# A change to a kernel

A Trainium2 kernel in raw Bass. Each change is traced through the code before it is run; then its result is given, and at the end why.

## The inputs

From the reference program:

~~~python
kernel_name = 'mk_prb_d1_jaxref_r4_9d6eb3'
_drawn_inputs = setup_inputs
def setup_inputs(seed: int=0):
    np.random.seed(seed)
    _w = jnp.asarray
    def _L0_attn_setup():
        import jax, jax.numpy as jnp
        import numpy as np
        N_HEAD = 16
        MA_K = 0.02
        LEAKY_SLOPE = 0.02
        NEG_INF = -1000000000.0
        def _heads(t, H):
            B, T, C = t.shape
            return t.reshape(B, T, H, C // H).transpose(0, 2, 1, 3)
        key = jax.random.key(seed)
        k1, k2, k3, k4 = jax.random.split(key, 4)
        B, T, C = (2, 512, 256)
        x = jax.random.normal(k1, (B, T, C), dtype=jnp.float32)
        s = 1.0 / np.sqrt(C)
        W_attn = jax.random.normal(k2, (C, 2 * C), dtype=jnp.float32) * s
        W_k2 = jax.random.normal(k3, (C, C), dtype=jnp.float32) * s
        W_proj = jax.random.normal(k4, (C, C), dtype=jnp.float32) * s
        return {'x': x, 'W_attn': W_attn, 'W_k2': W_k2, 'W_proj': W_proj}
    _L0_attn_in = _L0_attn_setup()
    def _L0_ffn_setup():
        import jax, jax.numpy as jnp
        import numpy as np
        DIM = 256
        def _reference_tuple_inner(x, W_r, W_k, W_v, mu_r, mu_k):
            B, T, C = x.shape
            x_prev = jnp.concatenate([jnp.zeros((B, 1, C), x.dtype), x[:, :-1, :]], axis=1)
            xr = mu_r * x + (1.0 - mu_r) * x_prev
            xk = mu_k * x + (1.0 - mu_k) * x_prev
            r = jax.nn.sigmoid(jnp.einsum('btc,dc->btd', xr, W_r))
            k = jnp.einsum('btc,dc->btd', xk, W_k)
            k_act = jnp.square(jax.nn.relu(k))
            out = r * jnp.einsum('btc,dc->btd', k_act, W_v)
            new_state = x[:, -1, :]
            return (out, new_state)
        key = jax.random.key(seed)
        ks = jax.random.split(key, 6)
        B, T, C = (8, 512, DIM)
        x = jax.random.normal(ks[0], (B, T, C), dtype=jnp.float32)
        s = 1.0 / np.sqrt(C)
        W_r = jax.random.uniform(ks[1], (C, C), jnp.float32, -s, s)
        W_k = jax.random.uniform(ks[2], (C, C), jnp.float32, -s, s)
        W_v = jax.random.uniform(ks[3], (C, C), jnp.float32, -s, s)
        mu_r = jax.random.uniform(ks[4], (C,), jnp.float32)
        mu_k = jax.random.uniform(ks[5], (C,), jnp.float32)
        return {'x': x, 'W_r': W_r, 'W_k': W_k, 'W_v': W_v, 'mu_r': mu_r, 'mu_k': mu_k}
    _L0_ffn_in = _L0_ffn_setup()
    _d = {'L0_attn_x': _L0_attn_in['x'], 'L0_attn_W_attn': _L0_attn_in['W_attn'], 'L0_attn_W_k2': _L0_attn_in['W_k2'], 'L0_attn_W_proj': _L0_attn_in['W_proj'], 'L0_ffn_W_r': _L0_ffn_in['W_r'], 'L0_ffn_W_k': _L0_ffn_in['W_k'], 'L0_ffn_W_v': _L0_ffn_in['W_v'], 'L0_ffn_mu_r': _L0_ffn_in['mu_r'], 'L0_ffn_mu_k': _L0_ffn_in['mu_k']}
    _x0 = _d['L0_attn_x']
    _d['L0_attn_x'] = jax.random.normal(jax.random.fold_in(jax.random.key(seed), 1), (4, 2048, 256), dtype=_x0.dtype)
    del _x0
    return _d
def setup_inputs(seed=0):
    import zlib
    import numpy as np
    out = dict(_drawn_inputs(seed))
    spreads = {}
    factors = {'L0_attn_W_k2': 64.0,
     'L0_ffn_W_r': 8.0,
     'L0_ffn_W_k': 8.0,
     'L0_ffn_W_v': 8.0,
     'L0_ffn_mu_r': 8.0,
     'L0_ffn_mu_k': 8.0,
     'L0_attn_W_attn': 8.0,
     'L0_attn_W_proj': 6.532}
    for name, (base, spread) in spreads.items():
        noise = np.random.default_rng([zlib.crc32(name.encode()), seed]).standard_normal(out[name].shape)
        drawn = base * np.exp(spread * noise) if base else spread * noise
        out[name] = jnp.asarray(drawn.astype(out[name].dtype))
    for name, factor in factors.items():
        out[name] = (out[name] * factor).astype(out[name].dtype)
    return out
~~~

## The kernel

This version passes the check below. Parts that the changes do not touch are left out, as marked.

~~~python
import concourse.bass as bass
from concourse import mybir
from contextlib import ExitStack
FP32 = mybir.dt.float32
BF16 = mybir.dt.bfloat16
ALU = mybir.AluOpType
ACT = mybir.ActivationFunctionType
AX = mybir.AxisListType
B, T, C = 4, 2048, 256
H = 16
D = C // H
P = 128
CB = C // P
CH = 512
NTILE = B * T // P
TPC = CH // P
CPB = T // CH
TPB = T // P
QH = 4
QPB = H // QH
NQ = B * QPB
PAD = 32
# ... lines 23 to 30 left out
START = 16
def at(i, count=1):
    return slice(i, i + count) if isinstance(i, int) else bass.ds(i, count)
class Scratch:
    def __init__(self, nc):
        def dram(name, shape, dt):
            return nc.dram_tensor(name, shape, dt, kind="Internal").ap()
        self.xn = dram("xn_scratch", [B * T + 1, C], FP32)
# ... lines 39 to 41 left out
        self.qa = dram("qa_scratch", [B, CB, P, T], FP32)
        self.ka = dram("ka_scratch", [B * T, C], FP32)
        self.res = dram("res_scratch", [B * T, C], FP32)
        self.y = dram("y_scratch", [NQ, P, T], FP32)
def project_stage(nc, ap, scr):
    with ExitStack() as ctx:
        def sb(name, shape, dt=FP32):
            return ctx.enter_context(nc.sbuf_tensor(name, shape, dt))
        def sem(name):
            return ctx.enter_context(nc.semaphore(name))
# ... lines 52 to 67 left out
        ident = sb("p_ident", [P, P])
        xn = [sb(f"xn{i}", [P, TPC, C]) for i in range(2)]
# ... lines 70 to 77 left out
        ka = sb("ka", [P, TPC, C])
# ... lines 79 to 81 left out
        res = sb("res", [P, TPC, C])
        bank = [ctx.enter_context(nc.psum_tensor(f"pbank{i}", [P, CH], FP32)) for i in range(8)]
        x_loaded = [sem(f"x_loaded{b}") for b in range(B)]
        w_loaded = sem("w_loaded")
        consts = sem("p_consts")
        zeroed = sem("p_zeroed")
# ... lines 88 to 95 left out
        def loop_sem(name):
            loop_sems.append(sem(name))
            return loop_sems[-1]
# ... lines 99 to 128 left out
        gate = sem("p_gate")
        NC = B * CPB
        x_rows = ap["x"].rearrange("b (n p) c -> p (b n) c", p=P)
        with nc.Block() as block:
            @block.sync
            def _(sp):
                for s in loop_sems:
                    sp.sem_inc(s, START)
                for b in range(B):
                    sp.dma_start(x_all[:, TPB * b:TPB * (b + 1), :],
                                 x_rows[:, TPB * b:TPB * (b + 1), :]).then_inc(x_loaded[b], 16)
                sp.wait_ge(zeroed, 1)
                sp.dma_start(scr.xn[B * T:B * T + 1, :], zrow[:, :]).then_inc(tail_stored, 16)
                sp.wait_ge(tail_stored, 16)
            @block.gpsimd
            def _(pool):
                nc.gpsimd.memset(zrow[:, :], 0.0).then_inc(zeroed, 1)
                nc.gpsimd.memset(ident[:, :], 0.0).then_inc(consts, 1)
                nc.gpsimd.memset(eps[:, :], EPS).then_inc(consts, 1)
                for i in range(2):
                    nc.gpsimd.memset(vpad[i][:, :, :, :], 0.0).then_inc(consts, 1)
                pool.wait_ge(consts, 4)
                nc.gpsimd.affine_select(out=ident[:, :], in_=ident[:, :], compare_op=ALU.not_equal, fill=1.0,
                                        base=0, pattern=[[-1, P]], channel_multiplier=1).then_inc(consts, 1)
                for i in range(2):
                    nc.gpsimd.memset(vpad[i][:, :, :, D:D + 1], 1.0).then_inc(consts, 1)
            @block.scalar
            def _(act):
                act.dma_start(w_attn[:, :, :], ap["w_attn"].rearrange("(k p) n -> p k n", p=P)).then_inc(w_loaded, 16)
                act.dma_start(w_k2[:, :, :], ap["w_k2"].rearrange("(k p) n -> p k n", p=P)).then_inc(w_loaded, 16)
                for i, name in enumerate(("w_r", "w_k", "w_v")):
                    act.dma_start(w_ffn[i][:, :, :],
                                  ap[name].rearrange("(k p) n -> p k n", p=P)).then_inc(w_loaded, 16)
                with nc.allow_non_contiguous_dma(reason="256 mixing weights, one per partition"):
                    for i, name in enumerate(("mu_r", "mu_k")):
                        act.dma_start(mu[:, i, :], ap[name].rearrange("(k p) -> p k", p=P)).then_inc(w_loaded, 16)
# ... lines 165 to 170 left out
                act.wait_ge(consts, 5)
                nc.scalar.activation(std[:, :], mv[:, :, 1], ACT.Sqrt, bias=eps[:, :]).then_inc(std_done, 1)
                act.wait_ge(w_loaded, 16 * 7)
            @block.tensor
            def _(pe):
                pe.wait_ge(w_loaded, 16 * 7)
                pe.wait_ge(consts, 5)
                for i in range(3):
                    for k in range(CB):
                        for m in range(CB):
                            last = nc.tensor.transpose(bank[CB * i + k][:, P * m:P * (m + 1)],
                                                       w_ffn[i][:, m, P * k:P * (k + 1)], ident[:, :])
                        last.then_inc(wt_done, 1)
            @block.vector
            def _(dve):
# ... lines 186 to 193 left out
                nc.vector.tensor_scalar(var[:, :], mv[:, :, 1], EPS, None, ALU.add).then_inc(chain, 1)
# ... lines 195 to 197 left out
                nc.vector.tensor_tensor(t1[:, :], inv[:, :], inv[:, :], ALU.mult).then_inc(chain, 1)
                dve.wait_ge(chain, 3)
                nc.vector.tensor_tensor(t2[:, :], t1[:, :], var[:, :], ALU.mult).then_inc(chain, 1)
                dve.wait_ge(chain, 4)
                nc.vector.tensor_scalar(t1[:, :], t2[:, :], -0.5, 1.5, ALU.mult, ALU.add).then_inc(chain, 1)
                dve.wait_ge(chain, 5)
                nc.vector.tensor_tensor(rstd[:, :], t1[:, :], inv[:, :], ALU.mult).then_inc(chain, 1)
                dve.wait_ge(chain, 6)
        with nc.Block() as block:
            @block.vector
            def _(dve):
                def normalise(c, tile0):
                    for j in range(TPC):
                        i = at(tile0 + j)
                        nc.vector.tensor_scalar(xn[c % 2][:, j, :], x_all[:, i, :].rearrange("p a c -> p (a c)"),
                                                mv[:, i, 0:1].rearrange("p a c -> p (a c)"), rstd[:, i],
                                                ALU.subtract, ALU.mult).then_inc(xn_done, 1)
                def batch(b, last):
                    for c in range(CPB):
# ... lines 217 to 225 left out
                        nc.vector.tensor_tensor(diff[:, :, :], cur[:, :, 1:CH + 1], cur[:, :, 0:CH],
                                                ALU.subtract).then_inc(diff_done, 1)
                        dve.wait_ge(diff_done, START + n + 1)
                        for use, dst, free in ((1, xk, kt_done), (0, xr, r_done)):
                            dve.wait_ge(free, START + n * 2)
                            for k in range(CB):
                                nc.vector.scalar_tensor_tensor(
                                    out=dst[:, k, :], in0=diff[:, k, :], scalar=mu[:, use, k:k + 1],
                                    in1=cur[:, k, 0:CH], op0=ALU.mult, op1=ALU.add).then_inc(mixed, 1)
                        for m in range(4):
# ... lines 236 to 239 left out
                            nc.vector.tensor_tensor(rest[m % 2][:, :], bank[2 + m][:, :], part[:, m, 0, :],
                                                    ALU.subtract).then_inc(rest_done, 1)
# ... lines 242 to 251 left out
                        for u in range(2):
                            dve.wait_ge(v_done, START + n * 2 + u + 1)
                            dve.wait_ge(gate_done, START + n * 2 + u + 1)
                            gate = rgate[:, 2 * u:2 * u + 2, :].rearrange("p a c -> p (a c)")
                            out = res[:, 2 * u:2 * u + 2, :].rearrange("p a c -> p (a c)")
                            nc.vector.tensor_tensor(out, bank[4 + u][:, :], gate, ALU.mult).then_inc(rv_done, 1)
                            dve.wait_ge(rv_done, START + n * 2 + u + 1)
                            nc.vector.tensor_tensor(
                                out, out, x_all[:, at(n * TPC + 2 * u, 2), :].rearrange("p a c -> p (a c)"),
                                ALU.add).then_inc(res_done, 1)
# ... lines 262 to 266 left out
            def _(pe):
# ... lines 268 to 326 left out
            def _(act):
# ... lines 328 to 367 left out
            def _(pool):
                with pool.Fori(0, B) as b:
                    for c in range(CPB):
                        n = b * CPB + c
                        pool.wait_ge(xn_done, START + n * TPC + TPC)
                        pool.wait_ge(v_stored[c % 2], START + (b * 2 + c // 2) * 16 * QPB)
                        pool.sem_inc(gate, 1)
# ... lines 375 to 378 left out
                        for m in range(4):
                            pool.wait_ge(rest_done, START + n * 4 + m + 1)
                            pool.sem_inc(gate, 1)
                            nc.gpsimd.tensor_copy(part[:, m, 1, :], rest[m % 2][:, :]).then_inc(mid_done, 1)
                            pool.wait_ge(mid_done, START + n * 4 + m + 1)
                            nc.gpsimd.tensor_tensor(part[:, m, 2, :], rest[m % 2][:, :], part[:, m, 1, :],
                                                    ALU.subtract).then_inc(low_done, 1)
                        pool.wait_ge(v_done, START + n * 2)
                        for m in range(CB):
                            pool.wait_ge(relu_done, START + n * 2 + m + 1)
                            nc.gpsimd.tensor_tensor(kact[:, m, :], krelu[:, m, :], krelu[:, m, :],
                                                    ALU.mult).then_inc(kact_done, 1)
            @block.sync
            def _(sp):
                def rows(dram, n):
                    return dram[at(n * CH, CH), :].rearrange("(j p) c -> p j c", p=P)
                with sp.Fori(0, B) as b:
                    for c in range(CPB):
# ... lines 397 to 399 left out
                        sp.dma_start(rows(scr.xn, n), xn[c % 2][:, :, :]).then_inc(xn_stored[c % 2], 16)
# ... lines 401 to 416 left out
                        sp.dma_start(rows(scr.ka, n), ka[:, :, :]).then_inc(ka_stored, 16)
                        sp.wait_ge(res_done, START + n * 2 + 2)
                        sp.dma_start(rows(scr.res, n), res[:, :, :]).then_inc(res_stored, 16)
                for i in range(2):
                    sp.wait_ge(xn_stored[i], START + NC // 2 * 16)
                    sp.wait_ge(v_stored[i], START + NC // 2 * 16 * QPB)
# ... lines 423 to 426 left out
def attention_stage(nc, scr):
    NK = T // P
    BUFS = 3
# ... lines 430 to 441 left out
    def width(u):
        i, _, seg = u
# ... lines 444 to 451 left out
    with ExitStack() as ctx:
        def sb(name, shape, dt=FP32):
            return ctx.enter_context(nc.sbuf_tensor(name, shape, dt))
        def sem(name):
            return ctx.enter_context(nc.semaphore(name))
# ... lines 457 to 466 left out
        ident = sb("a_ident", [P, P], BF16)
# ... lines 468 to 472 left out
        consts = sem("a_consts")
        loop_sems = []
        def loop_sem(name):
            loop_sems.append(sem(name))
            return loop_sems[-1]
        q_loaded = [loop_sem(f"q_loaded{i}") for i in range(BUFS)]
        v_loaded = [loop_sem(f"v_loaded{i}") for i in range(BUFS)]
        m_loaded = [loop_sem(f"m_loaded{i}") for i in range(BUFS)]
# ... lines 481 to 487 left out
        gate = sem("a_gate")
        y_stored = [loop_sem(f"y_stored{i}") for i in range(2)]
        with nc.Block() as block:
            @block.sync
            def _(sp):
                for s in loop_sems:
                    sp.sem_inc(s, START)
            @block.vector
            def _(dve):
                nc.vector.memset(pmax[:, :, :], -3.0e38).then_inc(consts, 1)
                for i in range(BUFS):
                    nc.vector.memset(kst[i][SR:MR, :, :], 1.0).then_inc(consts, 1)
            @block.gpsimd
            def _(pool):
                nc.gpsimd.memset(ident[:, :], 0.0).then_inc(consts, 1)
                nc.gpsimd.memset(mask_kq[:, :], 0.0).then_inc(consts, 1)
                nc.gpsimd.memset(mask_qk[:, :], 0.0).then_inc(consts, 1)
                pool.wait_ge(consts, BUFS + 4)
                nc.gpsimd.affine_select(out=ident[:, :], in_=ident[:, :], compare_op=ALU.not_equal, fill=1.0,
                                        base=0, pattern=[[-1, P]], channel_multiplier=1).then_inc(consts, 1)
                nc.gpsimd.affine_select(out=mask_kq[:, :], in_=mask_kq[:, :], compare_op=ALU.is_ge, fill=MASKED,
                                        base=0, pattern=[[1, P]], channel_multiplier=-1).then_inc(consts, 1)
                nc.gpsimd.affine_select(out=mask_qk[:, :], in_=mask_qk[:, :], compare_op=ALU.is_ge, fill=MASKED,
                                        base=0, pattern=[[-1, P]], channel_multiplier=1).then_inc(consts, 1)
# ... lines 512 to 519 left out
        with nc.Block() as block:
            @block.sync
            def _(sp):
                def load(n, buf):
                    for i, part in enumerate(Q_PARTS):
                        sp.dma_start(qst[buf][D * i:D * (i + 1), :, :],
                                     scr.q[at(n), part, :, :].rearrange("a (h d) t -> d (a h) t", d=D)
                                     ).then_inc(q_loaded[buf], 16)
                    for i, part in enumerate(K_PARTS):
                        sp.dma_start(kst[buf][D * i:D * (i + 1), :, :],
                                     scr.k[at(n), part, :, :].rearrange("a (h d) t -> d (a h) t", d=D)
                                     ).then_inc(q_loaded[buf], 16)
                    for i in range(VQ):
                        some = slice(NK // VQ * i, NK // VQ * (i + 1))
                        sp.dma_start(val[buf][:, some, :],
                                     scr.v[at(n), :, :].rearrange("a (j p) w -> p (a j) w", p=P)[:, some, :]
                                     ).then_inc(v_loaded[buf], 16)
                def store(n, c):
                    sp.wait_ge(acc_copied, START + (n - 1) * CPB + c + 1)
                    sp.dma_start(scr.y[at(n - 1), :, CH * c:CH * (c + 1)].rearrange("a p t -> (a p) t"),
                                 yt[c % 2][:, :]).then_inc(y_stored[c % 2], 16)
                def rows(n, buf):
                    sp.wait_ge(peak_read, START + n * NU + NU)
                    for i in range(NS):
                        sp.dma_start(qst[buf][SR + i:SR + i + 1, :, :].rearrange("a h (i t) -> a (h i) t", t=P),
                                     mrow[:, i, :]).then_inc(m_loaded[buf], 16)
                def step(r, s, more):
                    n = r * BUFS + s
                    sp.wait_ge(pv_done, START + (n - 1) * NB)
                    if more:
                        load(n + 1, (s + 1) % BUFS)
                    for c in range(CPB - 1):
                        store(n, c)
                    rows(n, s % BUFS)
                    store(n, CPB - 1)
# ... lines 555 to 567 left out
            def _(pe):
# ... lines 569 to 580 left out
                def turn(r, s):
# ... lines 582 to 585 left out
                    pe.sem_inc(gate, 1)
# ... lines 587 to 619 left out
                def step(r, s, peaks, main):
# ... lines 621 to 627 left out
                    pe.wait_ge(m_loaded[(s - 1) % BUFS], START + 16 * NS * filled(r, s - 1))
# ... lines 629 to 644 left out
                pe.wait_ge(consts, BUFS + 7)
                steps(pe, step)
            @block.scalar
            def _(act):
                def step(r, s, peaks, main):
                    if not main:
                        return
                    m = r * BUFS + s - 1
                    for b, (c, j) in enumerate(blocks):
                        wd = CH - cut(c, j)
                        act.wait_ge(pv_done, START + m * NB + b - PAIRS + 1)
                        for half in range(2):
                            p = prob[(2 * (NB * (s - 1) + b) + half) % (2 * PAIRS)]
                            act.wait_ge(scored, START + m * 2 * NB + 2 * b + half + 1)
                            nc.scalar.activation(p[:, :, 0:wd], score[half][:, :, 0:wd], ACT.Exp,
                                                 scale=SCALE).then_inc(exp_done, 1)
                        if c and j == 0:
                            copy_sums(m, c - 1, b)
                    copy_sums(m, CPB - 1, NB)
# ... lines 664 to 669 left out
            def _(dve):
                def step(r, s, peaks, main):
# ... lines 672 to 674 left out
                    for w, u in enumerate(units):
# ... lines 676 to 679 left out
                        nc.vector.tensor_reduce(pmax[:, NK * h + i, seg:seg + 1],
                                                slot[(NU * s + w) % SLOTS][:, 0:width(u)], AX.X,
                                                ALU.max).then_inc(peak_read, 1)
                    dve.wait_ge(peak_read, START + n * NU + NU - 1)
                    nc.vector.tensor_reduce(nmax[:, :], pmax[:, :, :], AX.X, ALU.max, negate=True
# ... lines 685 to 688 left out
                    nc.vector.tensor_tensor(nrest[:, :], nmax[:, :], npart[:, 0, :], ALU.subtract
# ... lines 690 to 693 left out
                    nc.vector.tensor_tensor(npart[:, 2, :], nrest[:, :], npart[:, 1, :], ALU.subtract
                                            ).then_inc(nmax_done, 1)
                    dve.wait_ge(peak_scored, START + n * NU + NU)
                    back = (s - 1) % BUFS
                    fills = r + (s - 1) // BUFS + 1
                    dve.wait_ge(m_loaded[back], START + 16 * NS * fills)
                    nc.vector.tensor_copy(mrow[:, :, :].rearrange("p s t -> p (s t)"),
                                          slot[(NU * s + NU - 1) % SLOTS][:, :].bitcast(BF16)[0:NK * QH, 0:NS * P]
                                          ).then_inc(peak_read, 1)
                dve.wait_ge(consts, BUFS + 7)
                steps(dve, step)
def mix_stage(nc, ap, scr):
    TILES = 2
# ... lines 707 to 712 stand in the diff
        def sem(name):
            return ctx.enter_context(nc.semaphore(name))
        w_proj = sb("w_proj", [P, CB, C])
# ... lines 716 to 760 stand in the diff
        snew_done = loop_sem("m_snew")
        state_done = loop_sem("m_state")
        z_done = loop_sem("m_z")
        ysum_done = loop_sem("m_ysum")
        w_done = loop_sem("m_w")
# ... lines 766 to 877 stand in the diff
                    pe.wait_ge(y2t_done, START + m + 1)
                    pe.wait_ge(ysumt_done, START + m)
                    for q in range(QPB):
                        last = nc.tensor.transpose(zbank[:, P * q:P * (q + 1)], y2t[k % 2][:, P * q:P * (q + 1)],
                                                   ident[:, :])
# ... lines 883 to 893 stand in the diff
                    pe.wait_ge(ysum_done, START + m + 1)
                    for g in range(CB):
                        last = nc.tensor.transpose(
                            zbank[:, P * g:P * (g + 1)],
                            ysum[k % 2][:, GH * g:GH * (g + 1), :].rearrange("p h d -> p (h d)"), ident[:, :])
                    last.then_inc(w_done, 1)
                    pe.wait_ge(ysumt_done, START + m + 1)
                    pe.wait_ge(y_done, START + m + 1 + more)
                    for g in range(CB):
                        last = nc.tensor.matmul(ybank[:, 0:C], ysumt[k % 2][:, g, :], w_proj[:, g, :],
                                                start=(g == 0), stop=(g == CB - 1))
                    last.then_inc(p_done, 1)
                def step(r, last):
# ... lines 907 to 912 stand in the diff
                        turn_back(r, k)
                        if more:
# ... lines 915 to 920 stand in the diff
                    step(r, False)
# ... lines 922 to 942 stand in the diff
                    m = r * NI + k
                    act.wait_ge(o_done, START + m + 1)
                    act.wait_ge(z_done, START + m - 1)
                    nc.scalar.activation(y2t[k % 2][:, :], obank[:, :, :].rearrange("p q t -> p (q t)"),
                                         ACT.Copy).then_inc(y2t_done, 1)
                def both(r, k):
                    m = r * NI + k
                    act.wait_ge(w_done, START + m + 1)
                    act.wait_ge(p_done, START + m - 1)
                    nc.scalar.activation(ysumt[k % 2][:, :, :].rearrange("p g t -> p (g t)"), zbank[:, 0:C],
                                         ACT.Copy).then_inc(ysumt_done, 1)
                def step(r, last):
                    for k in range(NI):
                        back(r, k)
                        if not (last and k == NI - 1):
                            turned(r + (k + 1) // NI, (k + 1) % NI)
                        both(r, k)
                turned(0, 0)
                with act.Fori(0, STEPS - 1) as r:
                    step(r, False)
                step(STEPS - 1, True)
            @block.vector
            def _(dve):
                def attention(r, k):
                    m = r * NI + k
                    dve.wait_ge(yt_done, START + m + 1)
# ... lines 969 to 1026 stand in the diff
              mu_r=mu_r, mu_k=mu_k, out=out)
    scr = Scratch(nc)
    project_stage(nc, ap, scr)
    attention_stage(nc, scr)
    mix_stage(nc, ap, scr)
_INS = ['L0_attn_x', 'L0_attn_W_attn', 'L0_attn_W_k2', 'L0_attn_W_proj', 'L0_ffn_W_r', 'L0_ffn_W_k',
        'L0_ffn_W_v', 'L0_ffn_mu_r', 'L0_ffn_mu_k']
_OUTS = [((B, T, C), 'float32')]
def kernel(**inputs):
    import numpy as _np
# ... lines 1037 to 1052 left out
~~~

## The check

Each version is built for the chip and then run in the instruction-level simulator with its race detector on. The run must end, and the outputs must be finite and agree with the reference within bounds. A version can fail by a data race, a semaphore race, a deadlock, NaN or inf, wrong values, a read of memory that it has not written, or a refusal by the build. The simulator fills memory that was never written with NaN and refuses most reads of bytes that still belong to an earlier tile. The race detector takes semaphore waits and drains, with what follows from them, as order. Queue order serves between TensorE's matmuls and transposes, except in the row-tile case below; on another engine it does not order a compute instruction's write after an earlier compute instruction's read, whatever the distance. It also counts as data races, when nothing orders them, two engines on one PSUM bank and 32-partition quadrant, reads included; two matmuls from different row tiles of one tiling mode into one bank and quadrant; and two Pool instructions in which different Q7 cores both read or both write the same 16 partitions, the cores being counted from each operand's start partition. A wait on an engine's compute instruction covers its earlier compute instructions. Most reads of SBUF or PSUM bytes last written under another tensor's name are refused, padding included.

## Change 1, to the kernel above

~~~diff
--- before.py
+++ after.py
@@ -707,6 +707,7 @@
     NI = TILES * B
     STEPS = TPB // TILES
     GH = P // D
+    LOADS = 5 + GH
     with ExitStack() as ctx:
         def sb(name, shape, dt=FP32):
             return ctx.enter_context(nc.sbuf_tensor(name, shape, dt))
@@ -716,45 +717,47 @@
         ident = sb("m_ident", [P, P])
         strict = sb("strict", [P, P])
         own = sb("own", [P, H])
-        parity = sb("parity", [P, 2])
-        yraw = [sb(f"yraw{i}", [P, QPB, P]) for i in range(NI)]
-        vnext = [sb(f"vnext{i}", [P, C]) for i in range(NI)]
-        qa = [sb(f"qa{i}", [P, CB, P]) for i in range(NI)]
-        ka = [sb(f"ka{i}", [P, C]) for i in range(NI)]
-        res = [sb(f"mres{i}", [P, C]) for i in range(NI)]
-        qsplit = [sb(f"qsplit{i}", [P, CB, 2, P]) for i in range(2)]
+        yraw = [sb(f"yraw{i}", [P, QPB, TILES * P]) for i in range(B)]
+        vnext = [sb(f"vnext{i}", [P, TILES, C]) for i in range(B)]
+        qa = [sb(f"qa{i}", [P, CB, TILES * P]) for i in range(B)]
+        qexp = [sb(f"qexp{i}", [P, CB, GH, TILES * P]) for i in range(B)]
+        ka = [sb(f"ka{i}", [P, TILES, C]) for i in range(B)]
+        res = [sb(f"mres{i}", [P, TILES, C]) for i in range(B)]
+        state = [sb(f"state{i}", [P, C]) for i in range(B)]
         kat = [sb(f"kat{i}", [P, CB, P]) for i in range(2)]
         den = [sb(f"den{i}", [P, H]) for i in range(2)]
         y = [sb(f"y{i}", [P, H, D]) for i in range(2)]
-        e = [sb(f"e{i}", [P, C]) for i in range(2)]
-        am = [sb(f"am{i}", [P, 4, CB, 2, P]) for i in range(2)]
-        state = [sb(f"state{i}", [P, H, PAD]) for i in range(B)]
-        snew = [sb(f"snew{i}", [P, H, D]) for i in range(2)]
+        e = [sb(f"e{i}", [P, H, PAD]) for i in range(2)]
+        am = [sb(f"am{i}", [P, QPB, QH, P]) for i in range(2)]
+        snew = [sb(f"snew{i}", [P, C]) for i in range(2)]
         y2t = [sb(f"y2t{i}", [P, QPB * P]) for i in range(2)]
+        yi = [sb(f"yi{i}", [P, H, D]) for i in range(2)]
         ysum = [sb(f"ysum{i}", [P, H, D]) for i in range(2)]
         ysumt = [sb(f"ysumt{i}", [P, CB, P]) for i in range(2)]
         outt = [sb(f"outt{i}", [P, C]) for i in range(2)]
-        abank = [ctx.enter_context(nc.psum_tensor(f"abank{i}", [P, CB, 2, P], FP32)) for i in range(4)]
+        abank = [ctx.enter_context(nc.psum_tensor(f"abank{i}", [P, QH, P], FP32)) for i in range(QPB)]
         ybank = ctx.enter_context(nc.psum_tensor("ybank", [P, CH], FP32))
         zbank = ctx.enter_context(nc.psum_tensor("zbank", [P, CH], FP32))
         obank = ctx.enter_context(nc.psum_tensor("obank", [P, QPB, P], FP32))
         kbank = ctx.enter_context(nc.psum_tensor("kbank", [P, CH], FP32))
         consts = sem("m_consts")
+        zeroed = [sem(f"m_zeroed{i}") for i in range(B)]
         w_loaded = sem("m_w_loaded")
         loop_sems = []
         def loop_sem(name):
             loop_sems.append(sem(name))
             return loop_sems[-1]
-        loaded = [loop_sem(f"m_loaded{i}") for i in range(NI)]
+        loaded = [loop_sem(f"m_loaded{i}") for i in range(B)]
         yt_done = loop_sem("m_yt")
         den_done = loop_sem("m_den")
         y_done = loop_sem("m_y")
         e_done = loop_sem("m_e")
         kt_done = loop_sem("m_kt")
         kat_done = loop_sem("m_kat")
-        split_done = loop_sem("m_split")
         a_done = loop_sem("m_a")
         am_done = loop_sem("m_am")
+        i_done = loop_sem("m_i")
+        yi_done = loop_sem("m_yi")
         o_done = loop_sem("m_o")
         y2t_done = loop_sem("m_y2t")
         s_done = loop_sem("m_s")
@@ -766,112 +769,93 @@
         ysumt_done = loop_sem("m_ysumt")
         p_done = loop_sem("m_p")
         out_done = loop_sem("m_out")
-        gate = sem("m_gate")
         stored = [loop_sem(f"m_stored{i}") for i in range(2)]
+        CONSTS = 5 + 4 + B
         with nc.Block() as block:
             @block.sync
             def _(sp):
+                def load(r, b):
+                    col = slice(r * TILES * P, (r + 1) * TILES * P) if isinstance(r, int) \
+                        else bass.ds(r * (TILES * P), TILES * P)
+                    row = r * (TILES * P) + b * T
+                    def tokens(dram, first):
+                        return dram[at(first, TILES * P), :].rearrange("(i p) c -> p i c", p=P)
+                    sp.dma_start(yraw[b][:, :, :], scr.y[QPB * b:QPB * (b + 1), :, col].rearrange("q p t -> p q t")
+                                 ).then_inc(loaded[b], 16)
+                    sp.dma_start(ka[b][:, :, :], tokens(scr.ka, row)).then_inc(loaded[b], 16)
+                    sp.dma_start(vnext[b][:, :, :], tokens(scr.xn, row + 1)).then_inc(loaded[b], 16)
+                    sp.dma_start(qa[b][:, :, :], scr.qa[b, :, :, col].rearrange("k p t -> p k t")
+                                 ).then_inc(loaded[b], 16)
+                    for h in range(GH):
+                        rows = slice(D * h, D * (h + 1))
+                        sp.dma_start(qexp[b][rows, :, h, :], scr.qa[b, :, rows, col].rearrange("k p t -> p k t")
+                                     ).then_inc(loaded[b], 16)
+                    sp.dma_start(res[b][:, :, :], tokens(scr.res, row)).then_inc(loaded[b], 16)
+                def store(r, k):
+                    m = r * NI + k
+                    row = (r * TILES + k // B) * P
+                    sp.wait_ge(out_done, START + m + 1)
+                    sp.dma_start(ap["out"][k % B, at(row, P), :], outt[k % 2][:, :]).then_inc(stored[k % 2], 16)
                 for s in loop_sems:
                     sp.sem_inc(s, START)
                 sp.dma_start(w_proj[:, :, :], ap["w_proj"].rearrange("(k p) n -> p k n", p=P)).then_inc(w_loaded, 16)
-                sp.wait_ge(w_loaded, 16)
-            @block.vector
-            def _(dve):
                 for b in range(B):
-                    nc.vector.memset(state[b][:, :, :], 0.0).then_inc(consts, 1)
-                dve.wait_ge(consts, B + 7)
-                for i in range(2):
-                    nc.vector.tensor_reduce(parity[:, i:i + 1],
-                                            own[:, 0:GH].rearrange("p (g i) -> p i g", i=2)[:, i, :],
-                                            AX.X, ALU.add).then_inc(consts, 1)
-            @block.gpsimd
-            def _(pool):
-                nc.gpsimd.memset(ident[:, :], 0.0).then_inc(consts, 1)
-                nc.gpsimd.memset(strict[:, :], 1.0).then_inc(consts, 1)
-                nc.gpsimd.memset(own[:, :], 1.0).then_inc(consts, 1)
-                pool.wait_ge(consts, B + 3)
-                nc.gpsimd.affine_select(out=ident[:, :], in_=ident[:, :], compare_op=ALU.not_equal, fill=1.0,
-                                        base=0, pattern=[[-1, P]], channel_multiplier=1).then_inc(consts, 1)
-                nc.gpsimd.affine_select(out=strict[:, :], in_=strict[:, :], compare_op=ALU.is_gt, fill=0.0,
-                                        base=0, pattern=[[1, P]], channel_multiplier=-1).then_inc(consts, 1)
-                rows = own[:, :].rearrange("p (g h) -> p g h", g=CB)
-                nc.gpsimd.affine_select(out=rows, in_=rows, compare_op=ALU.is_ge, fill=0.0,
-                                        base=0, pattern=[[0, CB], [-D, GH]], channel_multiplier=1).then_inc(consts, 1)
-                pool.wait_ge(consts, B + 6)
-                nc.gpsimd.affine_select(out=rows, in_=rows, compare_op=ALU.is_ge, fill=0.0,
-                                        base=D - 1, pattern=[[0, CB], [D, GH]],
-                                        channel_multiplier=-1).then_inc(consts, 1)
-        with nc.Block() as block:
-            @block.sync
-            def _(sp):
-                def load(r, k):
-                    b = k % B
-                    i = r * TILES + k // B
-                    row = i * P + b * T
-                    sp.dma_start(yraw[k][:, :, :],
-                                 scr.y[QPB * b:QPB * (b + 1), :, at(i * P, P)].rearrange("q p t -> p q t")
-                                 ).then_inc(loaded[k], 16)
-                    sp.dma_start(ka[k][:, :], scr.ka[at(row, P), :]).then_inc(loaded[k], 16)
-                    sp.dma_start(qa[k][:, :, :],
-                                 scr.qa[b, :, :, at(i * P, P)].rearrange("k p t -> p k t")).then_inc(loaded[k], 16)
-                    sp.dma_start(vnext[k][:, :], scr.xn[at(row + 1, P), :]).then_inc(loaded[k], 16)
-                    sp.dma_start(res[k][:, :], scr.res[at(row, P), :]).then_inc(loaded[k], 16)
-                def store(r, k):
-                    m = r * NI + k
-                    row = (r * TILES + k // B) * P
-                    sp.wait_ge(out_done, START + m + 1)
-                    sp.dma_start(ap["out"][k % B, at(row, P), :], outt[k % 2][:, :]).then_inc(stored[k % 2], 16)
-                for k in range(NI):
-                    load(0, k)
+                    sp.wait_ge(zeroed[b], 1)
+                    load(0, b)
                 with sp.Fori(0, STEPS - 1) as r:
                     for k in range(NI):
                         store(r, k)
-                        load(r + 1, k)
+                        if k >= NI - B:
+                            load(r + 1, k % B)
                 for k in range(NI):
                     store(STEPS - 1, k)
                 for i in range(2):
                     sp.wait_ge(stored[i], START + STEPS * NI // 2 * 16)
             @block.tensor
             def _(pe):
+                def span(k):
+                    return slice(P * (k // B), P * (k // B + 1))
                 def turn(r, k):
                     m = r * NI + k
-                    pe.wait_ge(loaded[k], START + r * 80 + 80)
+                    b = k % B
+                    pe.wait_ge(loaded[b], START + r * (16 * LOADS) + 16 * LOADS)
                     pe.wait_ge(out_done, START + m - 1)
                     for q in range(QPB):
-                        last = nc.tensor.transpose(ybank[:, P * q:P * (q + 1)], yraw[k][:, q, :], ident[:, :])
+                        last = nc.tensor.transpose(ybank[:, P * q:P * (q + 1)], yraw[b][:, q, span(k)], ident[:, :])
                     last.then_inc(yt_done, 1)
+                    pe.wait_ge(yi_done, START + m)
                     pe.wait_ge(snew_done, START + m - 1)
                     for g in range(CB):
-                        last = nc.tensor.transpose(kbank[:, P * g:P * (g + 1)], ka[k][:, P * g:P * (g + 1)],
+                        last = nc.tensor.transpose(kbank[:, P * g:P * (g + 1)], ka[b][:, k // B, P * g:P * (g + 1)],
                                                    ident[:, :])
                     last.then_inc(kt_done, 1)
                 def inner(r, k):
                     m = r * NI + k
                     pe.wait_ge(kat_done, START + m + 1)
-                    pe.wait_ge(split_done, START + m * 2 + 2)
-                    for a in range(4):
-                        pe.wait_ge(am_done, START + m * 4 - 4 + a + 1)
-                        rows = slice(PAD * a, PAD * (a + 1))
-                        for g in range(CB):
-                            last = nc.tensor.matmul(abank[a][:, g, :, :], kat[k % 2][rows, g, :],
-                                                    qsplit[k % 2][rows, g, :, :], start=True, stop=True)
-                        last.then_inc(a_done, 1)
+                    for a in range(QPB):
+                        pe.wait_ge(am_done, START + m * QPB - QPB + a + 1)
+                        g, h0 = a * QH // GH, a * QH % GH
+                        nc.tensor.matmul(abank[a][:, :, :], kat[k % 2][:, g, :],
+                                         qexp[k % B][:, g, h0:h0 + QH, span(k)],
+                                         start=True, stop=True).then_inc(a_done, 1)
+                def carried(r, k):
+                    m = r * NI + k
+                    pe.wait_ge(state_done, START + m - B + 1)
+                    pe.wait_ge(kat_done, START + m + 1)
+                    pe.wait_ge(snew_done, START + m)
+                    for g in range(CB):
+                        last = nc.tensor.matmul(kbank[:, P * g:P * (g + 1)], qa[k % B][:, g, span(k)],
+                                                state[k % B][:, P * g:P * (g + 1)], start=True, stop=True)
+                    last.then_inc(i_done, 1)
                 def apply(r, k):
                     m = r * NI + k
                     pe.wait_ge(y2t_done, START + m)
-                    pe.wait_ge(state_done, START + m - B + 1)
-                    for q in range(QPB):
-                        nc.tensor.matmul(obank[:, q, :], state[k % B][:, QH * q:QH * (q + 1), :],
-                                         qa[k][:, q * QH // GH, :], start=(q == 0), stop=False, skip_group_check=True)
                     pe.wait_ge(e_done, START + m + 1)
-                    pe.wait_ge(am_done, START + m * 4 + 4)
-                    for q in range(QPB):
-                        for h in range(QH * q, QH * (q + 1)):
-                            g, a, par = h // GH, h % GH // 2, h % 2
-                            j = h % QH
-                            last = nc.tensor.matmul(obank[PAD * j:PAD * j + D, q, :],
-                                                    e[k % 2][:, D * h:D * (h + 1)], am[k % 2][:, a, g, par, :],
-                                                    start=False, stop=True, skip_group_check=True)
+                    pe.wait_ge(am_done, START + m * QPB + QPB)
+                    for a in range(QPB):
+                        for j in range(QH):
+                            last = nc.tensor.matmul(obank[PAD * j:PAD * (j + 1), a, :], e[k % 2][:, QH * a + j, :],
+                                                    am[k % 2][:, a, j, :], start=True, stop=True)
                     last.then_inc(o_done, 1)
                 def turn_back(r, k):
                     m = r * NI + k
@@ -883,11 +867,12 @@
                     last.then_inc(z_done, 1)
                 def update(r, k, more):
                     m = r * NI + k
+                    pe.wait_ge(yi_done, START + m + 1)
                     pe.wait_ge(kat_done, START + m + 1 + more)
-                    pe.wait_ge(snew_done, START + m)
                     for g in range(CB):
-                        last = nc.tensor.matmul(kbank[:, C + P * g:C + P * (g + 1)], ka[k][:, P * g:P * (g + 1)],
-                                                e[k % 2][:, P * g:P * (g + 1)], start=True, stop=True)
+                        last = nc.tensor.matmul(kbank[:, C + P * g:C + P * (g + 1)],
+                                                ka[k % B][:, k // B, P * g:P * (g + 1)],
+                                                e[k % 2][:, GH * g:GH * (g + 1), 0:D], start=True, stop=True)
                     last.then_inc(s_done, 1)
                 def project(r, k, more):
                     m = r * NI + k
@@ -907,6 +892,7 @@
                     for k in range(NI):
                         more = not (last and k == NI - 1)
                         r1, k1 = r + (k + 1) // NI, (k + 1) % NI
+                        carried(r, k)
                         apply(r, k)
                         if more:
                             turn(r1, k1)
@@ -915,6 +901,8 @@
                             inner(r1, k1)
                         update(r, k, more)
                         project(r, k, more)
+                pe.wait_ge(consts, CONSTS)
+                pe.wait_ge(w_loaded, 16)
                 turn(0, 0)
                 inner(0, 0)
                 with pe.Fori(0, STEPS - 1) as r:
@@ -922,21 +910,57 @@
                 step(STEPS - 1, True)
             @block.gpsimd
             def _(pool):
-                with pool.Fori(0, STEPS) as r:
+                nc.gpsimd.memset(ident[:, :], 0.0).then_inc(consts, 1)
+                nc.gpsimd.memset(strict[:, :], 1.0).then_inc(consts, 1)
+                nc.gpsimd.memset(own[:, :], 1.0).then_inc(consts, 1)
+                for i in range(2):
+                    nc.gpsimd.memset(e[i][:, :, :], 0.0).then_inc(consts, 1)
+                pool.wait_ge(consts, 5)
+                nc.gpsimd.affine_select(out=ident[:, :], in_=ident[:, :], compare_op=ALU.not_equal, fill=1.0,
+                                        base=0, pattern=[[-1, P]], channel_multiplier=1).then_inc(consts, 1)
+                nc.gpsimd.affine_select(out=strict[:, :], in_=strict[:, :], compare_op=ALU.is_gt, fill=0.0,
+                                        base=0, pattern=[[1, P]], channel_multiplier=-1).then_inc(consts, 1)
+                rows = own[:, :].rearrange("p (g h) -> p g h", g=CB)
+                nc.gpsimd.affine_select(out=rows, in_=rows, compare_op=ALU.is_ge, fill=0.0,
+                                        base=0, pattern=[[0, CB], [-D, GH]], channel_multiplier=1).then_inc(consts, 1)
+                pool.wait_ge(consts, 8)
+                nc.gpsimd.affine_select(out=rows, in_=rows, compare_op=ALU.is_ge, fill=0.0,
+                                        base=D - 1, pattern=[[0, CB], [D, GH]],
+                                        channel_multiplier=-1).then_inc(consts, 1)
+                for b in range(B):
+                    nc.gpsimd.memset(state[b][:, :], 0.0).then_inc(consts, 1)
+                for b in (2, 3):
+                    nc.gpsimd.memset(qexp[b][:, :, :, :], 0.0).then_inc(zeroed[b], 1)
+                def error(r, k):
+                    m = r * NI + k
+                    pool.wait_ge(loaded[k % B], START + r * (16 * LOADS) + 16 * LOADS)
+                    pool.wait_ge(y_done, START + m + 1)
+                    pool.wait_ge(s_done, START + m - 1)
+                    nc.gpsimd.tensor_tensor(e[k % 2][:, :, 0:D], y[k % 2][:, :, :],
+                                            vnext[k % B][:, k // B, :].rearrange("p (h d) -> p h d", d=D),
+                                            ALU.subtract).then_inc(e_done, 1)
+                def keep(r, k):
+                    m = r * NI + k
+                    pool.wait_ge(i_done, START + m + 1)
+                    pool.wait_ge(snew_done, START + m + 1)
+                    nc.gpsimd.tensor_tensor(state[k % B][:, :], state[k % B][:, :], snew[k % 2][:, :],
+                                            ALU.add).then_inc(state_done, 1)
+                pool.wait_ge(consts, CONSTS)
+                error(0, 0)
+                with pool.Fori(0, STEPS - 1) as r:
                     for k in range(NI):
-                        m = r * NI + k
-                        pool.wait_ge(loaded[k], START + r * 80 + 80)
-                        pool.wait_ge(a_done, START + m * 4 - 4)
-                        pool.sem_inc(gate, 1)
-                        for i in range(2):
-                            nc.gpsimd.tensor_scalar(qsplit[k % 2][:, :, i, :], qa[k][:, :, :], parity[:, i:i + 1],
-                                                    None, ALU.mult).then_inc(split_done, 1)
+                        error(r + (k + 1) // NI, (k + 1) % NI)
+                        keep(r, k)
+                for k in range(NI):
+                    if k < NI - 1:
+                        error(STEPS - 1, k + 1)
+                    keep(STEPS - 1, k)
             @block.scalar
             def _(act):
                 def turned(r, k):
                     m = r * NI + k
                     act.wait_ge(kt_done, START + m + 1)
-                    act.wait_ge(a_done, START + m * 4 - 4)
+                    act.wait_ge(a_done, START + m * QPB - QPB)
                     nc.scalar.activation(kat[k % 2][:, :, :].rearrange("p g t -> p (g t)"), kbank[:, 0:C],
                                          ACT.Copy).then_inc(kat_done, 1)
                 def back(r, k):
@@ -969,58 +993,65 @@
                     sums = ybank[:, :].rearrange("p (h w) -> p h w", w=PAD)
                     nc.vector.reciprocal(den[k % 2][:, :], sums[:, :, D]).then_inc(den_done, 1)
                     dve.wait_ge(den_done, START + m + 1)
-                    dve.wait_ge(ysum_done, START + m - 1)
+                    dve.wait_ge(yi_done, START + m - 1)
+                    dve.wait_ge(e_done, START + m - 1)
                     nc.vector.tensor_tensor(y[k % 2][:, :, :], sums[:, :, 0:D],
                                             den[k % 2][:, :].unsqueeze(2).to_broadcast([P, H, D]),
                                             ALU.mult).then_inc(y_done, 1)
+                def masks(r, k):
+                    m = r * NI + k
+                    dve.wait_ge(o_done, START + m - 1)
+                    for a in range(QPB):
+                        dve.wait_ge(a_done, START + m * QPB + a + 1)
+                        nc.vector.tensor_tensor(am[k % 2][:, a, :, :], abank[a][:, :, :],
+                                                strict[:, :].unsqueeze(1).to_broadcast([P, QH, P]),
+                                                ALU.mult).then_inc(am_done, 1)
+                def carried(r, k):
+                    m = r * NI + k
+                    dve.wait_ge(i_done, START + m + 1)
                     dve.wait_ge(y_done, START + m + 1)
-                    dve.wait_ge(s_done, START + m - 1)
-                    nc.vector.tensor_tensor(e[k % 2][:, :], y[k % 2][:, :, :].rearrange("p h d -> p (h d)"),
-                                            vnext[k][:, :], ALU.subtract).then_inc(e_done, 1)
-                def masks(r, k):
-                    m = r * NI + k
-                    dve.wait_ge(o_done, START + m - 1)
-                    for a in range(4):
-                        dve.wait_ge(a_done, START + m * 4 + a + 1)
-                        nc.vector.tensor_tensor(am[k % 2][:, a, :, :, :].rearrange("p g i t -> p (g i) t"),
-                                                abank[a][:, :, :, :].rearrange("p g i t -> p (g i) t"),
-                                                strict[:, :].unsqueeze(1).to_broadcast([P, 2 * CB, P]),
-                                                ALU.mult).then_inc(am_done, 1)
+                    dve.wait_ge(ysum_done, START + m - 1)
+                    nc.vector.tensor_tensor(yi[k % 2][:, :, :], kbank[:, 0:C].rearrange("p (h d) -> p h d", d=D),
+                                            y[k % 2][:, :, :], ALU.add).then_inc(yi_done, 1)
                 def total(r, k):
                     m = r * NI + k
                     dve.wait_ge(z_done, START + m + 1)
+                    dve.wait_ge(yi_done, START + m + 1)
                     dve.wait_ge(w_done, START + m - 1)
                     nc.vector.tensor_tensor(ysum[k % 2][:, :, :],
                                             zbank[:, :].rearrange("p (h w) -> p h w", w=PAD)[:, :, 0:D],
-                                            y[k % 2][:, :, :], ALU.add).then_inc(ysum_done, 1)
+                                            yi[k % 2][:, :, :], ALU.add).then_inc(ysum_done, 1)
                 def finish(r, k):
                     m = r * NI + k
                     dve.wait_ge(s_done, START + m + 1)
-                    nc.vector.tensor_tensor(snew[k % 2][:, :, :],
+                    dve.wait_ge(state_done, START + m - 1)
+                    nc.vector.tensor_tensor(snew[k % 2][:, :].rearrange("p (h d) -> p h d", d=D),
                                             kbank[:, C:2 * C].rearrange("p (h d) -> p h d", d=D),
                                             own[:, :].unsqueeze(2).to_broadcast([P, H, D]),
                                             ALU.mult).then_inc(snew_done, 1)
-                    dve.wait_ge(snew_done, START + m + 1)
-                    nc.vector.tensor_tensor(state[k % B][:, :, 0:D], state[k % B][:, :, 0:D], snew[k % 2][:, :, :],
-                                            ALU.add).then_inc(state_done, 1)
                     dve.wait_ge(p_done, START + m + 1)
                     dve.wait_ge(stored[k % 2], START + (r * (NI // 2) + k // 2) * 16)
-                    nc.vector.tensor_tensor(outt[k % 2][:, :], ybank[:, 0:C], res[k][:, :],
+                    nc.vector.tensor_tensor(outt[k % 2][:, :], ybank[:, 0:C], res[k % B][:, k // B, :],
                                             ALU.add).then_inc(out_done, 1)
                 def step(r, last):
                     for k in range(NI):
                         more = not (last and k == NI - 1)
                         r1, k1 = r + (k + 1) // NI, (k + 1) % NI
+                        carried(r, k)
                         if more:
                             attention(r1, k1)
                         total(r, k)
                         if more:
                             masks(r1, k1)
                         finish(r, k)
+                for b in (0, 1):
+                    nc.vector.memset(qexp[b][:, :, :, :], 0.0).then_inc(zeroed[b], 1)
+                dve.wait_ge(consts, CONSTS)
                 attention(0, 0)
                 masks(0, 0)
                 with dve.Fori(0, STEPS - 1) as r:
                     step(r, False)
+                step(STEPS - 1, True)
                 step(STEPS - 1, True)
 def build(nc, x, w_attn, w_k2, w_proj, w_r, w_k, w_v, mu_r, mu_k, out):
     ap = dict(x=x, w_attn=w_attn, w_k2=w_k2, w_proj=w_proj, w_r=w_r, w_k=w_k, w_v=w_v,
~~~

### Trace

**Step 1. The diff, hunk by hunk.**
- Hunk 1 adds `LOADS = 5 + GH` = 13 (GH = 8).
- Hunk 2 makes `yraw`, `vnext`, `qa`, `ka` and `res` per-batch buffers holding two tiles. It adds `qexp`, `yi` and the semaphores `zeroed`, `i_done`, `yi_done`; reshapes `e`, `am`, `state`, `snew`, `abank`; drops `parity`, `qsplit`, `split_done`.
- Hunk 3 drops `gate`, sets `CONSTS = 5 + 4 + B` = 13, merges the setup block into the main block, and rewrites the loads and PE's `turn`, `inner`, `carried`, `apply`.
- Hunks 4 to 6 change `update`, insert `carried(r, k)` into PE's step, and add PE's opening waits.
- Hunk 7 gives Pool the constants, `error` and `keep`, and adapts ACT's `a_done` wait.
- Hunk 8 rewrites DVE's stage, adds `carried`, moves the state update away, and adds a second `step(STEPS - 1, True)` after the loop.

**Step 2. Do load counts match?** `load` issues `yraw`, `ka`, `vnext`, `qa`, eight `qexp` copies and `res`: 4 + 8 + 1 = 13. PE and Pool wait for START + 208(r+1). In `qexp[b][rows, :, h, :]` both sides are [16, 2, 256]. The zeroing of `qexp` is ordered by `sp.wait_ge(zeroed[b], 1)`: DVE serves b = 0, 1 and Pool 2, 3. The counts match.

**Step 3. Are the constants complete?** Pool increments `consts` 5 times, then 3, 1 and 4: total 13. The waits at 5 and 8 precede the dependent `affine_select` calls. The merged block still orders START: PE's first `loaded` wait needs SP's loads, issued after every `sem_inc(s, START)`, and the other loop users follow from PE or from `loaded`.

**Step 4. Space and operands.** SBUF here comes to about 157 KiB, far below the limit. PSUM holds four `abank`, plus `ybank`, `zbank`, `obank` and `kbank`: 8 banks. `abank[a][:, :, :]` is 512 fp32 columns, one bank. Pool touches only SBUF. DVE's `yi` add has one PSUM input. The `apply` outputs start at partitions 0, 32, 64 and 96, 32 wide, with K = 128, so they are column tiles of one row tile. Each `start=True` covers its own quadrant and nothing accumulates later. The pad columns of `e` are zero from the memset.

**Step 5. Does kbank collide?** For trip m, PE's `carried` writes columns 0:C after `kat_done` ≥ START+m+1 (ACT has read) and `snew_done` ≥ START+m (DVE has finished m-1). `turn(m+1)` waits `yi_done` ≥ START+m+1, so DVE's read of the carried product is over. `update(m)` waits `kat_done` for the next tile and `yi_done`. DVE's `finish` then waits `s_done`. At m = 0, `carried` needs `state_done` ≥ 13, which START meets. Ordered at both ends.

**Step 6. SBUF reuse in the normal trips.** `error(m)` overwrites `e[m % 2]` after `s_done` ≥ START+m-1, so `update(m-2)` is past. `attention(m)` overwrites `y` after `yi_done` and `e_done` ≥ START+m-1, so both readers of m-2 are past. `finish(m)` overwrites `snew[m % 2]` after `state_done` ≥ START+m-1, so `keep(m-2)` is past. `keep(m)` alters `state[b]` after `i_done` ≥ START+m+1. For loading, `store(r, 4+b)` waits `out_done`, by which point both tiles of batch b have been consumed.

**Step 7. Is there a cycle?** DVE runs `carried(m)`, `attention(m+1)`, `total(m)`, `masks(m+1)`, `finish(m)`. PE runs `carried`, `apply`, `turn(m+1)`, `turn_back`, `inner(m+1)`, `update`, `project`. Pool runs `error(m+1)`, which needs attention(m+1) and update(m-1), then `keep(m)`. Each wait points at work issued earlier along this chain, so no cycle appears.

**Step 8. Values.** Group a uses g = a·4//8 and h0 = a·4%8, so slot j is head 4a+j, matching `e[k % 2][:, QH * a + j, :]`. The off-head rows of `qexp` are zero, isolating one head. `qa` times the block-diagonal `state` lands as (h d), then `yi` and `ysum` add it once. One pass is right.

**Step 9. What does the repeated call do?** STEPS = 8, NI = 8. DVE's loop covers r = 0..6, and the first `step(7, True)` covers m = 56..63. The second call covers m = 56..63 again, and no other engine repeats. Does any wait block? `i_done`, `yt_done`, `z_done`, `a_done`, `s_done` and `p_done` already meet all their thresholds, as the first call waited for m = 63. The state and store thresholds are also reachable. So DVE does not hang; it executes every write again.

**Step 10. Is the repeated `finish(7, 0)` ordered behind the readers?** It writes `snew[0]` after `state_done` ≥ START+55. The last legitimate reader of `snew[0]` is Pool's `keep` for m = 62. The strongest `state_done` wait DVE made in the first call is at m = 63: START+62, covering keeps 0..61. PE's last is START+60. Pool issues `error(63)` before `keep(62)`, so `e_done` for 63 does not cover that keep either. Nothing orders Pool's read of `snew[0]` in keep(62) before DVE's new write.

**Step 11. The output buffers.** The same repeated `finish` writes `outt[0]` after `stored[0]` ≥ START+28·16 = START+448. The first call reached START+31·16 = START+496, covering stores of m = 0..60. The store of m = 62 reads `outt[0]` and brings the count to START+512; DVE never waits for it. The DMA read and the rewrite are unordered. `outt[1]` and the store of 63 stand alike. These writes could also put wrong rows in the output, as `attention` now reads projected values in `ybank`.

**Step 12. Could something else come sooner?** In the repeated trip k = 0, before `finish`, `yi[0]`, `den[1]`, `y[1]`, `ysum[0]` and `am[1]` are rewritten. Their earlier readers are covered through `p_done` ≥ START+64, waited on in the first call, and PE is idle by then. The extra increments come from the same in-order DVE after the genuine ones, so no different engine can meet a wait. A reciprocal of leftover projection values should be finite.

**Step 13. Weighing.** The restructuring itself holds together. The doubled last step on DVE alone is the fault: it rewrites `snew[0]` against Pool's keep of m = 62, and `outt[0]` against an in-flight store. The missing order exists on every schedule, so the race detector should report it ahead of any comparison of values. The forecast is a data race, with wrong values as the weaker alternative.

Verdict before the run: it fails with a data race (chance of passing: 3 in 100).

### Result

The version failed with a data race.

~~~text
RaceCondition: Single-core race (core 0)
READ(den1) without proper synchronization with prior op WRITE(den1) which is DVE instruction #3758, but this READ is only synchronized with DVE instructions through #3754.
Prior Instruction I-14985 : DVE Reciprocal wait:S[m_yt]>=74 out=[dt.float32@den1_set:[[16, 128], [1, 16]]] in=[dt.float32@ybank_set+16:[[512, 128], [32, 16]]]  update:S[m_den]++1
Current Instruction I-14989 : DVE TensorTensor wait:S[m_e]>=72 out=[dt.float32@y1_set:[[256, 128], [1, 256]]] in=[dt.float32@ybank_set:[[512, 128], [32, 16], [1, 16]], dt.float32@den1_set:[[16, 128], [1, 16], [0, 16]]] op=AluOpType.mult  update:S[m_y]++1
~~~

## Trying a fix

Step 9 found the repeated call. `m_yt`>=74 is m = 57: the second `attention(7, 1)` writes `den1`, but its `den_done` wait for 74 was met in the first pass, leaving the read unordered. Step 12 missed this. Dropping the duplicate cures every stale wait.

~~~diff
--- before.py
+++ after.py
@@ -1053,5 +1053,4 @@
                     step(r, False)
                 step(STEPS - 1, True)
-                step(STEPS - 1, True)
 def build(nc, x, w_attn, w_k2, w_proj, w_r, w_k, w_v, mu_r, mu_k, out):
     ap = dict(x=x, w_attn=w_attn, w_k2=w_k2, w_proj=w_proj, w_r=w_r, w_k=w_k, w_v=w_v,
~~~

With one final `step`, DVE covers m = 0..63 once, as PE, ACT, Pool and SP do, so each `den_done` threshold needs the reciprocal just issued. The `snew` and `outt` rewrites of steps 10 and 11 vanish too. No other engine needs the extra increments, and no space changes. What remains is a slip in the restructured buffers that the early race hid; the PSUM banks and reuse waits recount cleanly, so passing is likely. Chance of passing: 95 in 100.

The patched version passed the check.

The pass confirms that the repeated call was the only fault the check met; it does not show the `snew` and `outt` races of steps 10 and 11 on their own, and the patched version was not run on a chip. The patch cures the fault by taking away the second pass itself. It gives up nothing of the restructuring and no overlap. The printed stage shows no other place to mend.

## Why change 1 failed

The check counts semaphore waits and drains as order, not DVE's queue. The Trainium skill on VectorE's DRAIN also asks for a semaphore. Before the change one final pass made each `den_done` wait need the increment of the reciprocal just issued.

On a chip (not run) the `den1` hazard is real, but its result feeds only `y`, `yi` and `ysum`, which PE and Pool no longer read. Output damage would need `outt`'s rewrite to overtake a store, which is unclear.

The trace in hindsight. The forecast was right, and step 9 found the real source. The pair was not the one reported. Step 12 asks what comes sooner, lists `den[1]`, and tests only that "earlier readers are covered"; the new read after the new write was never tested. Step 13 therefore names "`snew[0]` against Pool's keep of m = 62" first, though the reported pair comes earlier in the same trip. The counts recomputed in steps 10 and 11 hold: START+55 and START+62; START+448, START+496 and START+512. Those two races are likely but unreported, and the patched version has neither. Step 11's reason for wrong rows is false: `attention` only reads `ybank` and does not feed `outt`; a store that had not yet read `outt` could take wrong rows, because the repeated `finish` adds `res` to the projection of m = 63 that `ybank` still holds. The patched version settles that the restructuring in steps 2 to 8 satisfies the check.

To carry over. When a block with absolute semaphore thresholds is run again, check each wait between a producer and its consumer inside the block, same-engine ones included: a count already reached no longer orders the new write before the new read. Check the waits that guard a buffer's reuse too: a lower count of the first pass does not cover that pass's last readers.
